# Start-up of the two-layer kernel: host-packed small inputs, whole-row weight loads, and a new order of TensorE's set-up work

A Trainium2 kernel in raw Bass, reviewed for correctness before it was run.

## The reference

~~~python
import numpy as np
import jax
import jax.numpy as jnp
def _softmax(x, axis=-1):
    return jax.nn.softmax(x, axis=axis)
def _gelu(x):
    return jax.nn.gelu(x, approximate=True)
def _silu(x):
    return jax.nn.silu(x)
def _sigmoid(x):
    return jax.nn.sigmoid(x)
def _layernorm(x, axis=-1, eps=1e-05):
    m = jnp.mean(x, axis=axis, keepdims=True)
    v = jnp.var(x, axis=axis, keepdims=True)
    return (x - m) / jnp.sqrt(v + eps)
def _scatter_add(tgt, idx, src, axis=0):
    return tgt.at[idx].add(src)
def _segment_sum(src, seg, n):
    return jax.ops.segment_sum(src, seg, n)
kernel_name = 'mk_adaln_ffn_d2_seqx_r8_b0f2a8'
def setup_inputs(seed: int=0):
    np.random.seed(seed)
    _w = jnp.asarray
    def _rec_inputs():
        import jax
        import jax.numpy as jnp
        _rk = jax.random.key(seed)
        x = -7.109e-05 + 0.9999 * jax.random.normal(jax.random.fold_in(_rk, 1), (128, 32, 512), jnp.float32)
        _lenS = 32 - jax.random.randint(jax.random.fold_in(_rk, 7), (128,), 0, max(1, 32 // 4) + 1, jnp.int32)
        _lenS2 = 32 - jax.random.randint(jax.random.fold_in(_rk, 8), (128,), 0, max(1, 32 // 4) + 1, jnp.int32)
        itok_B_0_15 = jax.random.randint(jax.random.fold_in(_rk, 11), (128,), 0, 16, jnp.int32)
        itok_B_0_30 = jax.random.randint(jax.random.fold_in(_rk, 12), (128,), 0, 31, jnp.int32)
        return (x, itok_B_0_15, itok_B_0_30)
    x, itok_B_0_15, itok_B_0_30 = _rec_inputs()
    def _L0_cond_setup():
        import jax, jax.numpy as jnp
        import numpy as np
        B, C, T = (64, 32, 512)
        S, D = (16, 32)
        key = jax.random.key(seed)
        k1, k2, k3 = jax.random.split(key, 3)
        x = jax.random.normal(k1, (B, C, T), dtype=jnp.float32)
        condition = jax.random.randint(k2, (B,), 0, S, dtype=jnp.int64)
        bound = float(np.sqrt(6.0 / C))
        weights = jax.random.uniform(k3, (S, C, D), dtype=jnp.float32, minval=-bound, maxval=bound)
        return {'x': x, 'condition': condition, 'weights': weights}
    _L0_cond_all = _L0_cond_setup()
    _L0_cond_in = {k: v for k, v in _L0_cond_all.items() if k in ('weights',)}
    del _L0_cond_all
    def _L0_ffn_setup():
        import math
        import jax, jax.numpy as jnp
        import numpy as np
        SCALING = 16.0 / 32.0
        def real_fourier_orthogonal_multiply(c):
            n = c.shape[-1]
            sqrt_n = math.sqrt(n)
            pair_scale = math.sqrt(n / 2.0)
            max_f = (n - 1) // 2
            work = c.astype(jnp.float32)
            dc = (work[..., 0] * sqrt_n)[..., None].astype(jnp.complex64)
            cos = work[..., 1:1 + 2 * max_f:2] * pair_scale
            sin = work[..., 2:2 + 2 * max_f:2] * pair_scale
            mid = (cos - 1j * sin).astype(jnp.complex64)
            parts = [dc, mid]
            if n % 2 == 0:
                parts.append((work[..., -1] * sqrt_n)[..., None].astype(jnp.complex64))
            spectrum = jnp.concatenate(parts, axis=-1)
            return jnp.fft.irfft(spectrum, n=n, axis=-1).astype(c.dtype)
        key = jax.random.key(seed)
        ks = jax.random.split(key, 9)
        B, S, D_in, D_out, R0, R1, E = (4, 256, 512, 512, 32, 8, 3)
        x = jax.random.normal(ks[0], (B, S, D_in), dtype=jnp.float32)
        W_base = jax.random.normal(ks[1], (D_out, D_in), dtype=jnp.float32) * 0.02
        b_base = jax.random.normal(ks[2], (D_out,), dtype=jnp.float32) * 0.02
        enc0 = jax.random.normal(ks[3], (R0, D_in), dtype=jnp.float32) * 0.02
        enc1 = jax.random.normal(ks[4], (R1, D_in), dtype=jnp.float32) * 0.02
        coefs0 = jax.random.normal(ks[5], (E, D_out, R0), dtype=jnp.float32) * 0.02
        coefs1 = jax.random.normal(ks[6], (E, D_out, R1), dtype=jnp.float32) * 0.02
        mask0 = jax.random.randint(ks[7], (E, D_out, R0), 0, 2).astype(bool)
        mask1 = jax.random.randint(ks[8], (E, D_out, R1), 0, 2).astype(bool)
        return dict(x=x, W_base=W_base, b_base=b_base, enc0=enc0, enc1=enc1, coefs0=coefs0, coefs1=coefs1, mask0=mask0, mask1=mask1)
    _L0_ffn_all = _L0_ffn_setup()
    _L0_ffn_in = {k: v for k, v in _L0_ffn_all.items() if k in ('W_base', 'b_base', 'enc0', 'enc1', 'coefs0', 'coefs1', 'mask0', 'mask1')}
    del _L0_ffn_all
    def _L1_cond_setup():
        import jax, jax.numpy as jnp
        import numpy as np
        B, C, D, T, S = (64, 32, 32, 512, 32)
        key = jax.random.key(seed)
        k1, k2, k3 = jax.random.split(key, 3)
        x = jax.random.normal(k1, (B, C, T), dtype=jnp.float32)
        subjects = jax.random.randint(k2, (B,), 0, S, dtype=jnp.int64)
        weights = jax.random.normal(k3, (S, C, D), dtype=jnp.float32) * (1.0 / np.sqrt(C))
        return {'x': x, 'subjects': subjects, 'weights': weights}
    _L1_cond_all = _L1_cond_setup()
    _L1_cond_in = {k: v for k, v in _L1_cond_all.items() if k in ('weights',)}
    del _L1_cond_all
    def _L1_ffn_setup():
        import jax, jax.numpy as jnp
        import numpy as np
        import math
        IN_DIM = 512
        FEATURES = 512
        BATCH, SEQ = (8, 256)
        key = jax.random.key(seed)
        kx, kk = jax.random.split(key)
        x = jax.random.normal(kx, (BATCH, SEQ, IN_DIM), dtype=jnp.float32)
        kernel = jax.random.randint(kk, (IN_DIM, FEATURES), 0, 2) > 0
        scale = jnp.asarray(1.0 / math.sqrt(IN_DIM), dtype=jnp.float32)
        return {'x': x, 'kernel': kernel, 'scale': scale}
    _L1_ffn_all = _L1_ffn_setup()
    _L1_ffn_in = {k: v for k, v in _L1_ffn_all.items() if k in ('kernel', 'scale')}
    del _L1_ffn_all
    return {'x': x, 'itok_B_0_15': itok_B_0_15, 'itok_B_0_30': itok_B_0_30, 'L0_cond_weights': _L0_cond_in['weights'], 'L0_ffn_W_base': _L0_ffn_in['W_base'], 'L0_ffn_b_base': _L0_ffn_in['b_base'], 'L0_ffn_enc0': _L0_ffn_in['enc0'], 'L0_ffn_enc1': _L0_ffn_in['enc1'], 'L0_ffn_coefs0': _L0_ffn_in['coefs0'], 'L0_ffn_coefs1': _L0_ffn_in['coefs1'], 'L0_ffn_mask0': _L0_ffn_in['mask0'], 'L0_ffn_mask1': _L0_ffn_in['mask1'], 'L1_cond_weights': _L1_cond_in['weights'], 'L1_ffn_kernel': _L1_ffn_in['kernel'], 'L1_ffn_scale': _L1_ffn_in['scale']}
def reference(x, itok_B_0_15, itok_B_0_30, L0_cond_weights, L0_ffn_W_base, L0_ffn_b_base, L0_ffn_enc0, L0_ffn_enc1, L0_ffn_coefs0, L0_ffn_coefs1, L0_ffn_mask0, L0_ffn_mask1, L1_cond_weights, L1_ffn_kernel, L1_ffn_scale):
    import jax
    import jax.numpy as jnp
    def _L0_cond_ref(x, condition, weights):
        import jax, jax.numpy as jnp
        import numpy as np
        B, C, T = (64, 32, 512)
        S, D = (16, 32)
        W = weights[condition]
        return jnp.einsum('bct,bcd->bdt', x, W)
    def _L0_ffn_ref(x, W_base, b_base, enc0, enc1, coefs0, coefs1, mask0, mask1):
        import math
        import jax, jax.numpy as jnp
        import numpy as np
        SCALING = 16.0 / 32.0
        def real_fourier_orthogonal_multiply(c):
            n = c.shape[-1]
            sqrt_n = math.sqrt(n)
            pair_scale = math.sqrt(n / 2.0)
            max_f = (n - 1) // 2
            work = c.astype(jnp.float32)
            dc = (work[..., 0] * sqrt_n)[..., None].astype(jnp.complex64)
            cos = work[..., 1:1 + 2 * max_f:2] * pair_scale
            sin = work[..., 2:2 + 2 * max_f:2] * pair_scale
            mid = (cos - 1j * sin).astype(jnp.complex64)
            parts = [dc, mid]
            if n % 2 == 0:
                parts.append((work[..., -1] * sqrt_n)[..., None].astype(jnp.complex64))
            spectrum = jnp.concatenate(parts, axis=-1)
            return jnp.fft.irfft(spectrum, n=n, axis=-1).astype(c.dtype)
        base = jnp.einsum('bsd,od->bso', x, W_base) + b_base
        e0 = jnp.einsum('bsd,rd->bsr', x, enc0)
        e1 = jnp.einsum('bsd,rd->bsr', x, enc1)
        w0 = coefs0 * mask0.astype(coefs0.dtype)
        w1 = coefs1 * mask1.astype(coefs1.dtype)
        decoded = jnp.einsum('bsr,eor->ebso', e0, w0) + jnp.einsum('bsr,eor->ebso', e1, w1)
        transformed = real_fourier_orthogonal_multiply(decoded)
        update = transformed.sum(axis=0)
        return base + update * SCALING
    def _L1_cond_ref(x, subjects, weights):
        import jax, jax.numpy as jnp
        import numpy as np
        B, C, D, T, S = (64, 32, 32, 512, 32)
        w = weights[subjects]
        return jnp.einsum('bct,bcd->bdt', x, w)
    def _L1_ffn_ref(x, kernel, scale):
        import jax, jax.numpy as jnp
        import numpy as np
        import math
        IN_DIM = 512
        FEATURES = 512
        BATCH, SEQ = (8, 256)
        w = kernel.astype(x.dtype) * 2.0 - 1.0
        return scale * jnp.einsum('bsi,if->bsf', x, w)
    x = x + _L0_ffn_ref(_L0_cond_ref(x, itok_B_0_15, L0_cond_weights), L0_ffn_W_base, L0_ffn_b_base, L0_ffn_enc0, L0_ffn_enc1, L0_ffn_coefs0, L0_ffn_coefs1, L0_ffn_mask0, L0_ffn_mask1)
    x = x + _L1_ffn_ref(_L1_cond_ref(x, itok_B_0_30, L1_cond_weights), L1_ffn_kernel, L1_ffn_scale)
    return x
_drawn_inputs = setup_inputs
def setup_inputs(seed=0):
    import zlib
    import numpy as np
    out = dict(_drawn_inputs(seed))
    spreads = {}
    factors = {'L0_ffn_b_base': 3.453, 'L0_ffn_enc1': 3.061, 'L0_ffn_coefs1': 3.163}
    for name, (base, spread) in spreads.items():
        noise = np.random.default_rng([zlib.crc32(name.encode()), seed]).standard_normal(out[name].shape)
        drawn = base * np.exp(spread * noise) if base else spread * noise
        out[name] = jnp.asarray(drawn.astype(out[name].dtype))
    for name, factor in factors.items():
        out[name] = (out[name] * factor).astype(out[name].dtype)
    return out
~~~

## The kernel before

This version passed the check below.

~~~python
from contextlib import ExitStack
import numpy as np
import concourse.bass as bass
from concourse import mybir
from concourse.bass import IndirectOffsetOnAxis
P = 128
SAMPLES, C, T = 128, 32, 512
PER_TILE = P // C
TILES = SAMPLES // PER_TILE
CHUNKS = T // P
KINDS0, KINDS1 = 16, 32
EXPERTS, R0, R1 = 3, 32, 8
R = R0 + R1
HALF = T // 2 + 1
SCALING = 16.0 / 32.0
LAYERS = 2
RING = 3
FIRST_MIX = 2
MIDDLE = TILES - 2
def fourier_basis():
    t = np.arange(HALF, dtype=np.float64)
    f = np.empty((T, HALF), np.float64)
    f[0] = 1.0 / np.sqrt(T)
    for k in range(1, (T - 1) // 2 + 1):
        angle = 2.0 * np.pi * ((k * t) % T) / T
        f[2 * k - 1] = np.sqrt(2.0 / T) * np.cos(angle)
        f[2 * k] = np.sqrt(2.0 / T) * np.sin(angle)
        f[2 * k, t * 2 % T == 0] = 0.0
    f[T - 1] = np.where(t % 2 == 0, 1.0, -1.0) / np.sqrt(T)
    return np.ascontiguousarray(f.reshape(P, CHUNKS // 2, 2, HALF).transpose(2, 0, 1, 3).astype(np.float32))
def build(nc, x, kind0, kind1, mix0, w_base, b_base, enc0, enc1, coefs0, coefs1, mask0, mask1,
          mix1, sign_bits, scale, basis, out):
    f32, f32r, u8 = mybir.dt.float32, mybir.dt.float32r, mybir.dt.uint8
    i32, u32 = mybir.dt.int32, mybir.dt.uint32
    ALU, ACT = mybir.AluOpType, mybir.ActivationFunctionType
    bf16 = mybir.dt.bfloat16
    x_tiles = x.rearrange("(n s) c t -> n (s c) t", s=PER_TILE)
    out_tiles = out.rearrange("(n s) c t -> n (s c) t", s=PER_TILE)
    mix_rows = [mix.rearrange("k c d -> (k c) d") for mix in (mix0, mix1)]
    ctx = ExitStack()
    with ctx:
        def sb(name, shape, dt):
            return ctx.enter_context(nc.sbuf_tensor(name, shape, dt))
        def bank(name):
            return ctx.enter_context(nc.psum_tensor(name, [P, T], f32))
        def sem(name):
            return ctx.enter_context(nc.semaphore(name))
        kinds = sb("kinds", [P, LAYERS, SAMPLES], i32)
        channel = sb("channel", [P, 1], i32)
        partition = sb("partition", [P, 1], i32)
        row_of = sb("row_of", [P, TILES, LAYERS], i32)
        row_now = sb("row_now", [P, RING, LAYERS], i32)
        gathered = sb("gathered", [P, RING, LAYERS, C], f32)
        blocks = sb("blocks", [P, RING, LAYERS, P], f32)
        idle = sb("idle", [P, T], bf16)
        w_sb = sb("w_sb", [P, CHUNKS, T], f32)
        basis_sb = sb("basis_sb", [P, 2, CHUNKS // 2, HALF], f32)
        coefs_sb = sb("coefs_sb", [P, EXPERTS, CHUNKS * R], f32)
        masks_sb = sb("masks_sb", [P, EXPERTS, CHUNKS * R], u8)
        masked = sb("masked", [P, EXPERTS, CHUNKS * R], f32)
        pair = sb("pair", [P, CHUNKS * R], f32)
        decode = sb("decode", [P, CHUNKS, P], f32)
        enc_sb = sb("enc_sb", [P, T], f32)
        odd_part = sb("odd_part", [P, HALF], f32)
        mirrored = sb("mirrored", [P, HALF], f32)
        constant2 = sb("constant2", [P, 1], f32)
        spectrum = sb("spectrum", [P, T], f32)
        bits_sb = sb("bits_sb", [P, CHUNKS, T], u8)
        a_high = sb("a_high", [P, CHUNKS, T], f32r)
        a_low = sb("a_low", [P, CHUNKS, T], f32r)
        b_sign = sb("b_sign", [P, CHUNKS, T], f32r)
        ident = sb("ident", [P, P], f32)
        bias = sb("bias", [P, T], f32)
        scale_sb = sb("scale_sb", [P, 1], f32)
        warm = sb("warm", [P, 1], f32)
        x_in = sb("x_in", [P, RING, T], f32)
        x1 = sb("x1", [P, RING, T], f32)
        y0_high = sb("y0_high", [P, T], f32r)
        y0_low = sb("y0_low", [P, T], f32r)
        y1_high = sb("y1_high", [P, T], f32r)
        y1_low = sb("y1_low", [P, T], f32r)
        y0_ps, y1_ps, f0_ps, f1_ps = bank("y0_ps"), bank("y1_ps"), bank("f0_ps"), bank("f1_ps")
        a_ps = [bank(f"a_ps{k}") for k in range(CHUNKS)]
        halves = [slice(half * T // 2, (half + 1) * T // 2) for half in range(2)]
        end_ps = [a_ps[half][:, 0:T // 2] for half in range(2)]
        mirror_sides = [slice(0, HALF), slice(HALF, T)]
        odd_ps, even_ps = y1_ps[:, 0:HALF], f1_ps[:, 0:HALF]
        kinds_loaded, partition_ready, channel_ready, row_of_ready = (
            sem("kinds_loaded"), sem("partition_ready"), sem("channel_ready"), sem("row_of_ready"))
        blocks_zero, idle_zero = sem("blocks_zero"), sem("idle_zero")
        w_loaded = [sem(f"w_loaded{half}") for half in range(2)]
        basis_loaded = [sem(f"basis_loaded{parity}") for parity in range(2)]
        coefs_loaded, masks_loaded = sem("coefs_loaded"), sem("masks_loaded")
        enc_loaded, bits_loaded, bias_loaded, scale_loaded = (
            sem("enc_loaded"), sem("bits_loaded"), sem("bias_loaded"), sem("scale_loaded"))
        ident_zero, ident_ready = sem("ident_zero"), sem("ident_ready")
        masked_ready, pair_ready, decode_ready = sem("masked_ready"), sem("pair_ready"), sem("decode_ready")
        enc_zero, decode_zero = sem("enc_zero"), sem("decode_zero")
        odd_done, even_done, odd_ready = sem("odd_done"), sem("even_done"), sem("odd_ready")
        constant_ready, mirrored_ready, spectrum_ready = sem("constant_ready"), sem("mirrored_ready"), sem("spectrum_ready")
        a_done, a_high_ready, a_low_ready, b_ready = sem("a_done"), sem("a_high_ready"), sem("a_low_ready"), sem("b_ready")
        x_loaded = [sem(f"x_loaded{s}") for s in range(RING)]
        stored = [sem(f"stored{s}") for s in range(RING)]
        rows_gathered = [sem(f"rows_gathered{s}") for s in range(RING)]
        rows_named = sem("rows_named")
        expanded = sem("expanded")
        ended = sem("ended")
        biased = sem("biased")
        mixed0, y0_high_ready, y0_low_ready, fed0, x1_ready = (
            sem("mixed0"), sem("y0_high_ready"), sem("y0_low_ready"), sem("fed0"), sem("x1_ready"))
        mixed1, y1_high_ready, y1_low_ready, fed1, out_ready = (
            sem("mixed1"), sem("y1_high_ready"), sem("y1_low_ready"), sem("fed1"), sem("out_ready"))
        block = ctx.enter_context(nc.Block())
        def load_w(queue, half):
            part = slice(half * T // 2, (half + 1) * T // 2)
            queue.dma_start(w_sb[:, :, part], w_base.rearrange("(c p) d -> p c d", p=P)[:, :, part]).then_inc(w_loaded[half], 16)
        @block.sync
        def _(sp):
            sp.dma_start(kinds[:, 0, :], kind0.partition_broadcast(P)).then_inc(kinds_loaded, 16)
            load_w(sp, 0)
            sp.dma_start(coefs_sb[:, :, CHUNKS * R0:], coefs1.rearrange("e (p q) r -> p e (q r)", q=CHUNKS)).then_inc(coefs_loaded, 16)
            sp.dma_start(basis_sb[:, 1], basis[1]).then_inc(basis_loaded[1], 16)
            sp.wait_ge(enc_zero, 1)
            sp.dma_start(enc_sb[0:R0, :], enc0).then_inc(enc_loaded, 16)
            sp.dma_start(enc_sb[R0:R, :], enc1).then_inc(enc_loaded, 16)
            sp.dma_start(bias[:, :], b_base.partition_broadcast(P)).then_inc(bias_loaded, 16)
            sp.dma_start(x_in[:, 1, :], x_tiles[1]).then_inc(x_loaded[1], 16)
            sp.dma_start(bits_sb[:, :, :], sign_bits.rearrange("(c p) f -> p c f", p=P)).then_inc(bits_loaded, 16)
            sp.dma_start(scale_sb[:, :], scale.partition_broadcast(P)).then_inc(scale_loaded, 16)
            sp.dma_start(x_in[:, 2, :], x_tiles[2]).then_inc(x_loaded[2], 16)
            def load(tile, slot):
                sp.wait_ge(mixed0, tile - RING + 1)
                sp.wait_ge(biased, tile - RING + 1)
                sp.dma_start(x_in[:, slot, :], x_tiles[bass.ds(tile, 1)].rearrange("a p t -> (a p) t")
                             ).then_inc(x_loaded[slot], 16)
            def store(tile, slot):
                sp.wait_ge(out_ready, tile + 1)
                sp.dma_start(out_tiles[bass.ds(tile, 1)].rearrange("a p t -> (a p) t"), x1[:, slot, :]
                             ).then_inc(stored[slot], 16)
            looped = (TILES - RING) // RING * RING
            with sp.Fori(0, looped, RING) as base:
                for u in range(RING):
                    load(base + u + RING, u)
                    store(base + u, u)
            for tile in range(looped, TILES - 1):
                if tile + RING < TILES:
                    load(tile + RING, tile % RING)
                store(tile, tile % RING)
            for half, columns in enumerate(halves):
                sp.wait_ge(out_ready, TILES + half)
                sp.dma_start(out_tiles[TILES - 1][:, columns], x1[:, (TILES - 1) % RING, columns]).then_inc(ended, 16)
            for slot in range(RING):
                sp.wait_ge(stored[slot], 16 * len(range(slot, TILES - 1, RING)))
            sp.wait_ge(ended, 32)
        @block.gpsimd
        def _(pool):
            pool.dma_start(masks_sb[:, :, 0:CHUNKS * R0], mask0.rearrange("e (p q) r -> p e (q r)", q=CHUNKS)).then_inc(masks_loaded, 16)
            pool.dma_start(masks_sb[:, :, CHUNKS * R0:], mask1.rearrange("e (p q) r -> p e (q r)", q=CHUNKS)).then_inc(masks_loaded, 16)
            nc.gpsimd.iota(partition[:, :], pattern=[[0, 1]], base=0, channel_multiplier=1).then_inc(partition_ready, 1)
            nc.gpsimd.memset(ident[:, :], 0.0).then_inc(ident_zero, 1)
            pool.wait_ge(ident_zero, 1)
            nc.gpsimd.affine_select(out=ident[:, :], in_=ident[:, :], compare_op=ALU.not_equal, fill=1.0, base=0,
                                    pattern=[[-1, P]], channel_multiplier=1).then_inc(ident_ready, 1)
            nc.gpsimd.memset(enc_sb[:, :], 0.0).then_inc(enc_zero, 1)
            def gather(rows, slot):
                for layer in range(LAYERS):
                    nc.gpsimd.indirect_dma_start(gathered[:, slot, layer, :], None, mix_rows[layer],
                                                 IndirectOffsetOnAxis(rows[:, layer:layer + 1].bitcast(u32), 0)
                                                 ).then_inc(rows_gathered[slot], 16)
            def add_bias(slot, turn):
                pool.wait_ge(x_loaded[slot], 16 * turn + 16)
                nc.gpsimd.tensor_tensor(out=x1[:, slot, :], in0=x_in[:, slot, :], in1=bias[:, :],
                                        op=ALU.add).then_inc(biased, 1)
            def name_rows(tile, slot):
                nc.gpsimd.tensor_copy(row_now[:, slot, :], row_of[:, bass.ds(tile, 1), :].rearrange("p a l -> p (a l)")
                                      ).then_inc(rows_named, 1)
            def prepare(tile, slot, turn, recycled=True, more=True):
                if more:
                    pool.wait_ge(expanded, PER_TILE * (tile + 1))
                    name_rows(tile + RING, slot)
                    pool.wait_ge(rows_named, tile + 1)
                if recycled:
                    pool.wait_ge(stored[slot], 16 * turn)
                add_bias(slot, turn)
                if more:
                    gather(row_now[:, slot, :], slot)
            pool.wait_ge(row_of_ready, PER_TILE)
            gather(row_of[:, 0, :], 0)
            for slot in range(1, RING):
                gather(row_of[:, slot, :], slot)
            pool.wait_ge(bias_loaded, 16)
            for slot in range(RING):
                prepare(slot, slot, 0, recycled=False)
            with pool.Fori(1, TILES // RING - 1) as turn:
                for slot in range(RING):
                    prepare(turn * RING + slot, slot, turn)
            for tile in range((TILES // RING - 1) * RING, TILES):
                prepare(tile, tile % RING, tile // RING, more=(tile + RING < TILES))
        @block.scalar
        def _(act):
            act.dma_start(kinds[:, 1, :], kind1.partition_broadcast(P)).then_inc(kinds_loaded, 16)
            act.dma_start(coefs_sb[:, :, 0:CHUNKS * R0], coefs0.rearrange("e (p q) r -> p e (q r)", q=CHUNKS)).then_inc(coefs_loaded, 16)
            act.dma_start(basis_sb[:, 0], basis[0]).then_inc(basis_loaded[0], 16)
            load_w(act, 1)
            act.dma_start(x_in[:, 0, :], x_tiles[0]).then_inc(x_loaded[0], 16)
            act.wait_ge(idle_zero, 1)
            nc.scalar.activation(warm[:, :], idle[:, 0:1], ACT.Copy)
            def expand(slot, turn):
                act.wait_ge(rows_gathered[slot], 16 * LAYERS * (turn + 1))
                for j in range(PER_TILE):
                    part = slice(j * C, (j + 1) * C)
                    nc.scalar.activation(blocks[part, slot, :, part], gathered[part, slot, :, :], ACT.Copy).then_inc(expanded, 1)
            act.wait_ge(odd_done, 1)
            nc.scalar.activation(odd_part[:, :], odd_ps, ACT.Copy, scale=SCALING).then_inc(odd_ready, 1)
            act.wait_ge(blocks_zero, 1)
            expand(0, 0)
            def high0(count):
                act.wait_ge(mixed0, count)
                nc.scalar.activation(y0_high[:, :], y0_ps[:, :], ACT.Copy).then_inc(y0_high_ready, 1)
            def high1(count):
                act.wait_ge(mixed1, count)
                nc.scalar.activation(y1_high[:, :], y1_ps[:, :], ACT.Copy).then_inc(y1_high_ready, 1)
            for k in range(CHUNKS):
                if k == FIRST_MIX:
                    high0(1)
                act.wait_ge(a_done, k + 1)
                nc.scalar.activation(a_high[:, k, :], a_ps[k][:, :], ACT.Copy).then_inc(a_high_ready, 1)
            expand(1, 0)
            expand(2, 0)
            high0(2)
            with act.Fori(0, MIDDLE // RING - 1) as turn:
                for u in range(RING):
                    high1(turn * RING + u + 1)
                    expand(u, turn + 1)
                    high0(turn * RING + u + 3)
            for tile in range(MIDDLE - RING, MIDDLE):
                high1(tile + 1)
                if tile + RING < TILES:
                    expand(tile % RING, tile // RING + 1)
                high0(tile + 3)
            high1(TILES - 1)
            high1(TILES)
        @block.vector
        def _(dve):
            nc.vector.memset(idle[:, :], 0.0).then_inc(idle_zero, 1)
            nc.vector.memset(blocks[:, :, :, :], 0.0).then_inc(blocks_zero, 1)
            nc.vector.memset(decode[:, :, :], 0.0).then_inc(decode_zero, 1)
            dve.wait_ge(partition_ready, 1)
            nc.vector.tensor_scalar(channel[:, :], partition[:, :], C - 1, None, ALU.bitwise_and).then_inc(channel_ready, 1)
            dve.wait_ge(channel_ready, 1)
            dve.wait_ge(kinds_loaded, 16 * LAYERS)
            for j in range(PER_TILE):
                part = slice(j * C, (j + 1) * C)
                nc.vector.tensor_scalar(row_of[part, :, :].rearrange("p n l -> p l n"), kinds[part, :, j::PER_TILE], float(C), channel[part, :],
                                        ALU.mult, ALU.add).then_inc(row_of_ready, 1)
            dve.wait_ge(coefs_loaded, 32)
            dve.wait_ge(masks_loaded, 32)
            nc.vector.tensor_tensor(out=masked[:, :, :], in0=coefs_sb[:, :, :], in1=masks_sb[:, :, :], op=ALU.mult).then_inc(masked_ready, 1)
            dve.wait_ge(masked_ready, 1)
            nc.vector.tensor_tensor(out=pair[:, :], in0=masked[:, 0, :], in1=masked[:, 1, :], op=ALU.add).then_inc(pair_ready, 1)
            dve.wait_ge(pair_ready, 1)
            dve.wait_ge(decode_zero, 1)
            for first, rank, at in ((0, R0, 0), (CHUNKS * R0, R1, R0)):
                part = slice(first, first + CHUNKS * rank)
                nc.vector.tensor_tensor(out=decode[:, :, at:at + rank], in0=pair[:, part].rearrange("p (q r) -> p q r", r=rank),
                                        in1=masked[:, 2, part].rearrange("p (q r) -> p q r", r=rank), op=ALU.add).then_inc(decode_ready, 1)
            dve.wait_ge(odd_ready, 1)
            nc.vector.tensor_scalar(constant2[:, :], odd_part[:, 0:1], 2.0, None, ALU.mult).then_inc(constant_ready, 1)
            dve.wait_ge(constant_ready, 1)
            nc.vector.tensor_scalar(mirrored[:, :], odd_part[:, :], -1.0, constant2[:, :], ALU.mult, ALU.add).then_inc(mirrored_ready, 1)
            dve.wait_ge(mirrored_ready, 1)
            dve.wait_ge(even_done, 1)
            nc.vector.scalar_tensor_tensor(out=spectrum[:, 0:HALF], in0=even_ps, scalar=SCALING, in1=odd_part[:, :],
                                           op0=ALU.mult, op1=ALU.add).then_inc(spectrum_ready, 1)
            nc.vector.scalar_tensor_tensor(out=spectrum[:, T - 1:HALF - 1:-1], in0=even_ps[:, 1:HALF - 1], scalar=SCALING,
                                           in1=mirrored[:, 1:HALF - 1], op0=ALU.mult, op1=ALU.add).then_inc(spectrum_ready, 1)
            def low0(count):
                dve.wait_ge(y0_high_ready, count)
                nc.vector.tensor_tensor(out=y0_low[:, :], in0=y0_ps[:, :], in1=y0_high[:, :].bitcast(f32),
                                        op=ALU.subtract).then_inc(y0_low_ready, 1)
            def low1(count):
                dve.wait_ge(y1_high_ready, count)
                nc.vector.tensor_tensor(out=y1_low[:, :], in0=y1_ps[:, :], in1=y1_high[:, :].bitcast(f32),
                                        op=ALU.subtract).then_inc(y1_low_ready, 1)
            def residual0(slot, count):
                dve.wait_ge(biased, count)
                dve.wait_ge(fed0, count)
                nc.vector.tensor_tensor(out=x1[:, slot, :], in0=f0_ps[:, :], in1=x1[:, slot, :],
                                        op=ALU.add).then_inc(x1_ready, 1)
            def residual1(slot, count):
                dve.wait_ge(fed1, count)
                nc.vector.scalar_tensor_tensor(out=x1[:, slot, :], in0=f1_ps[:, :], scalar=scale_sb[:, 0:1],
                                               in1=x1[:, slot, :], op0=ALU.mult, op1=ALU.add).then_inc(out_ready, 1)
            for k in range(CHUNKS):
                if k == FIRST_MIX:
                    low0(1)
                dve.wait_ge(a_high_ready, k + 1)
                nc.vector.tensor_tensor(out=a_low[:, k, :], in0=a_ps[k][:, :], in1=a_high[:, k, :].bitcast(f32),
                                        op=ALU.subtract).then_inc(a_low_ready, 1)
            residual0(0, 1)
            dve.wait_ge(bits_loaded, 16)
            nc.vector.tensor_scalar(b_sign[:, :, :], bits_sb[:, :, :], 2.0, -1.0, ALU.mult, ALU.add).then_inc(b_ready, 1)
            low0(2)
            dve.wait_ge(scale_loaded, 16)
            with dve.Fori(1, 1 + MIDDLE, RING) as base:
                for u in range(RING):
                    low1(base + u)
                    residual0((1 + u) % RING, base + u + 1)
                    low0(base + u + 2)
                    residual1(u, base + u)
            low1(TILES - 1)
            residual0((TILES - 1) % RING, TILES)
            dve.wait_ge(fed1, TILES - 1)
            low1(TILES)
            residual1((TILES - 2) % RING, TILES - 1)
            for half, columns in enumerate(halves):
                dve.wait_ge(fed1, TILES + half)
                nc.vector.scalar_tensor_tensor(out=x1[:, (TILES - 1) % RING, columns], in0=end_ps[half], scalar=scale_sb[:, 0:1],
                                               in1=x1[:, (TILES - 1) % RING, columns], op0=ALU.mult, op1=ALU.add).then_inc(out_ready, 1)
        @block.tensor
        def _(pe):
            pe.wait_ge(idle_zero, 1)
            def warm_up(count):
                for _ in range(count):
                    nc.tensor.matmul(f0_ps[:, :], idle[:, 0:P], idle[:, :], start=True, stop=True)
            def turn_w(half):
                pe.wait_ge(w_loaded[half], 16)
                for k in (2 * half, 2 * half + 1):
                    for c in range(CHUNKS):
                        nc.tensor.matmul(a_ps[k][:, c * P:(c + 1) * P], w_sb[:, c, k * P:(k + 1) * P], ident[:, :],
                                         start=(c == 0), stop=False, is_transpose=True, skip_group_check=True)
            warm_up(10)
            pe.wait_ge(ident_ready, 1)
            turn_w(0)
            warm_up(2)
            pe.wait_ge(decode_ready, 2)
            for parity, to, done in ((0, odd_ps, odd_done), (1, even_ps, even_done)):
                pe.wait_ge(basis_loaded[parity], 16)
                for n in range(CHUNKS // 2):
                    last = nc.tensor.matmul(to, decode[:, 2 * n + parity, :], basis_sb[:, parity, n, :],
                                            start=(n == 0), stop=(n == CHUNKS // 2 - 1))
                last.then_inc(done, 1)
            def mix(to, of, slot, layer):
                for k in range(CHUNKS):
                    last = nc.tensor.matmul(to[:, k * P:(k + 1) * P], of[:, k * P:(k + 1) * P],
                                            blocks[:, slot, layer, :], start=True, stop=True)
                return last
            def mix0_tile(tile, slot, turn):
                pe.wait_ge(x_loaded[slot], 16 * turn + 16)
                pe.wait_ge(expanded, PER_TILE * (tile + 1))
                mix(y0_ps, x_in[:, slot, :], slot, 0).then_inc(mixed0, 1)
            def mix1_tile(tile, slot):
                pe.wait_ge(x1_ready, tile + 1)
                mix(y1_ps, x1[:, slot, :], slot, 1).then_inc(mixed1, 1)
            def feed0(count, first=False):
                pe.wait_ge(y0_high_ready, count)
                def high(k):
                    if first:
                        pe.wait_ge(a_low_ready, k + 1)
                    for a in (a_high, a_low):
                        last = nc.tensor.matmul(f0_ps[:, :], y0_high[:, k * P:(k + 1) * P], a[:, k, :],
                                                start=(k == 0 and a is a_high), stop=(k == CHUNKS - 1 and a is a_low))
                    return last
                for k in range(CHUNKS - 1):
                    high(k)
                pe.wait_ge(y0_low_ready, count)
                if first:
                    pe.wait_ge(a_high_ready, CHUNKS)
                for k in range(CHUNKS):
                    nc.tensor.matmul(f0_ps[:, :], y0_low[:, k * P:(k + 1) * P], a_high[:, k, :], start=False, stop=False)
                high(CHUNKS - 1).then_inc(fed0, 1)
            def feed1_high(count, to=f1_ps[:, :], columns=slice(0, T)):
                pe.wait_ge(y1_high_ready, count)
                for k in range(CHUNKS):
                    nc.tensor.matmul(to, y1_high[:, k * P:(k + 1) * P], b_sign[:, k, columns], start=(k == 0), stop=False)
            def feed1_low(count, to=f1_ps[:, :], columns=slice(0, T)):
                pe.wait_ge(y1_low_ready, count)
                for k in range(CHUNKS):
                    last = nc.tensor.matmul(to, y1_low[:, k * P:(k + 1) * P], b_sign[:, k, columns],
                                            start=False, stop=(k == CHUNKS - 1))
                last.then_inc(fed1, 1)
            turn_w(1)
            pe.wait_ge(enc_loaded, 32)
            for k in range(CHUNKS):
                if k == FIRST_MIX:
                    mix0_tile(0, 0, 0)
                for n, columns in enumerate(mirror_sides if k == 0 else [slice(0, T)]):
                    if k == 0:
                        pe.wait_ge(spectrum_ready, n + 1)
                    last = nc.tensor.matmul(a_ps[k][:, columns], enc_sb[:, k * P:(k + 1) * P], spectrum[:, columns],
                                            start=False, stop=True, skip_group_check=True)
                last.then_inc(a_done, 1)
            feed0(1, first=True)
            mix0_tile(1, 1, 0)
            def step(tile, u, turn, first=False):
                mix1_tile(tile - 1, u % RING)
                feed0(tile + 1)
                mix0_tile(tile + 1, (u + 2) % RING, turn)
                if first:
                    pe.wait_ge(b_ready, 1)
                else:
                    pe.wait_ge(out_ready, tile - 1)
                feed1_high(tile)
                feed1_low(tile)
            for u in range(RING):
                step(1 + u, u, (2 + u) // RING, first=(u == 0))
            with pe.Fori(1, MIDDLE // RING) as turn:
                for u in range(RING):
                    step(turn * RING + 1 + u, u, turn + (2 + u) // RING)
            mix1_tile(TILES - 2, (TILES - 2) % RING)
            feed0(TILES)
            pe.wait_ge(out_ready, TILES - 2)
            feed1_high(TILES - 1)
            mix1_tile(TILES - 1, (TILES - 1) % RING)
            feed1_low(TILES - 1)
            for half in range(2):
                feed1_high(TILES, end_ps[half], halves[half])
            for half in range(2):
                feed1_low(TILES, end_ps[half], halves[half])
INPUTS = ["x", "itok_B_0_15", "itok_B_0_30", "L0_cond_weights", "L0_ffn_W_base", "L0_ffn_b_base", "L0_ffn_enc0",
          "L0_ffn_enc1", "L0_ffn_coefs0", "L0_ffn_coefs1", "L0_ffn_mask0", "L0_ffn_mask1", "L1_cond_weights",
          "L1_ffn_kernel", "L1_ffn_scale"]
def kernel(**inputs):
    import concourse.bacc as bacc
    from concourse.bass_utils import run_bass_kernel_spmd
    nc = bacc.Bacc("TRN2", target_bir_lowering=False, num_devices=1)
    arrays = {name: np.ascontiguousarray(inputs[name]) for name in INPUTS}
    arrays["fourier_basis"] = fourier_basis()
    args = [nc.dram_tensor(f"in_{name}", a.shape, mybir.dt.from_np(a.dtype), kind="ExternalInput").ap()
            for name, a in arrays.items()]
    out = nc.dram_tensor("out_x", (SAMPLES, C, T), mybir.dt.float32, kind="ExternalOutput").ap()
    build(nc, *args, out)
    result = run_bass_kernel_spmd(nc, [{f"in_{name}": a for name, a in arrays.items()}], core_ids=[0])
    return result.results[0]["out_x"]
~~~

## The change

The change shortens the start-up before the tile loop. The host packs the two kind vectors, the two encoders, the coefficient sets and the mask sets into one array each, already laid out by partition, so each arrives in a single contiguous DMA and the row indices come from one VectorE instruction. The base weight is split by row chunk rather than by column, so each half loads as whole rows. TensorE runs the Fourier matmuls as soon as `decode` is ready and transposes the weight afterwards, with warm-up matmuls covering the earlier wait.

~~~diff
--- before.py
+++ after.py
@@ -27,9 +27,9 @@
         f[2 * k] = np.sqrt(2.0 / T) * np.sin(angle)
         f[2 * k, t * 2 % T == 0] = 0.0
     f[T - 1] = np.where(t % 2 == 0, 1.0, -1.0) / np.sqrt(T)
     return np.ascontiguousarray(f.reshape(P, CHUNKS // 2, 2, HALF).transpose(2, 0, 1, 3).astype(np.float32))
-def build(nc, x, kind0, kind1, mix0, w_base, b_base, enc0, enc1, coefs0, coefs1, mask0, mask1,
+def build(nc, x, kinds_in, mix0, w_base, b_base, enc, coefs, masks,
           mix1, sign_bits, scale, basis, out):
     f32, f32r, u8 = mybir.dt.float32, mybir.dt.float32r, mybir.dt.uint8
     i32, u32 = mybir.dt.int32, mybir.dt.uint32
     ALU, ACT = mybir.AluOpType, mybir.ActivationFunctionType
@@ -44,9 +44,9 @@
         def bank(name):
             return ctx.enter_context(nc.psum_tensor(name, [P, T], f32))
         def sem(name):
             return ctx.enter_context(nc.semaphore(name))
-        kinds = sb("kinds", [P, LAYERS, SAMPLES], i32)
+        kinds = sb("kinds", [P, TILES, LAYERS], i32)
         channel = sb("channel", [P, 1], i32)
         partition = sb("partition", [P, 1], i32)
         row_of = sb("row_of", [P, TILES, LAYERS], i32)
         row_now = sb("row_now", [P, RING, LAYERS], i32)
@@ -111,19 +111,17 @@
         mixed1, y1_high_ready, y1_low_ready, fed1, out_ready = (
             sem("mixed1"), sem("y1_high_ready"), sem("y1_low_ready"), sem("fed1"), sem("out_ready"))
         block = ctx.enter_context(nc.Block())
         def load_w(queue, half):
-            part = slice(half * T // 2, (half + 1) * T // 2)
-            queue.dma_start(w_sb[:, :, part], w_base.rearrange("(c p) d -> p c d", p=P)[:, :, part]).then_inc(w_loaded[half], 16)
+            part = slice(2 * half, 2 * half + 2)
+            queue.dma_start(w_sb[:, part, :], w_base.rearrange("(c p) d -> p c d", p=P)[:, part, :]).then_inc(w_loaded[half], 16)
         @block.sync
         def _(sp):
-            sp.dma_start(kinds[:, 0, :], kind0.partition_broadcast(P)).then_inc(kinds_loaded, 16)
+            sp.dma_start(coefs_sb[:, :, :], coefs).then_inc(coefs_loaded, 16)
+            sp.dma_start(basis_sb[:, 1], basis[1]).then_inc(basis_loaded[1], 16)
             load_w(sp, 0)
-            sp.dma_start(coefs_sb[:, :, CHUNKS * R0:], coefs1.rearrange("e (p q) r -> p e (q r)", q=CHUNKS)).then_inc(coefs_loaded, 16)
-            sp.dma_start(basis_sb[:, 1], basis[1]).then_inc(basis_loaded[1], 16)
             sp.wait_ge(enc_zero, 1)
-            sp.dma_start(enc_sb[0:R0, :], enc0).then_inc(enc_loaded, 16)
-            sp.dma_start(enc_sb[R0:R, :], enc1).then_inc(enc_loaded, 16)
+            sp.dma_start(enc_sb[0:R, :], enc).then_inc(enc_loaded, 16)
             sp.dma_start(bias[:, :], b_base.partition_broadcast(P)).then_inc(bias_loaded, 16)
             sp.dma_start(x_in[:, 1, :], x_tiles[1]).then_inc(x_loaded[1], 16)
             sp.dma_start(bits_sb[:, :, :], sign_bits.rearrange("(c p) f -> p c f", p=P)).then_inc(bits_loaded, 16)
             sp.dma_start(scale_sb[:, :], scale.partition_broadcast(P)).then_inc(scale_loaded, 16)
@@ -153,10 +151,8 @@
                 sp.wait_ge(stored[slot], 16 * len(range(slot, TILES - 1, RING)))
             sp.wait_ge(ended, 32)
         @block.gpsimd
         def _(pool):
-            pool.dma_start(masks_sb[:, :, 0:CHUNKS * R0], mask0.rearrange("e (p q) r -> p e (q r)", q=CHUNKS)).then_inc(masks_loaded, 16)
-            pool.dma_start(masks_sb[:, :, CHUNKS * R0:], mask1.rearrange("e (p q) r -> p e (q r)", q=CHUNKS)).then_inc(masks_loaded, 16)
             nc.gpsimd.iota(partition[:, :], pattern=[[0, 1]], base=0, channel_multiplier=1).then_inc(partition_ready, 1)
             nc.gpsimd.memset(ident[:, :], 0.0).then_inc(ident_zero, 1)
             pool.wait_ge(ident_zero, 1)
             nc.gpsimd.affine_select(out=ident[:, :], in_=ident[:, :], compare_op=ALU.not_equal, fill=1.0, base=0,
@@ -183,9 +179,9 @@
                     pool.wait_ge(stored[slot], 16 * turn)
                 add_bias(slot, turn)
                 if more:
                     gather(row_now[:, slot, :], slot)
-            pool.wait_ge(row_of_ready, PER_TILE)
+            pool.wait_ge(row_of_ready, 1)
             gather(row_of[:, 0, :], 0)
             for slot in range(1, RING):
                 gather(row_of[:, slot, :], slot)
             pool.wait_ge(bias_loaded, 16)
@@ -197,10 +193,10 @@
             for tile in range((TILES // RING - 1) * RING, TILES):
                 prepare(tile, tile % RING, tile // RING, more=(tile + RING < TILES))
         @block.scalar
         def _(act):
-            act.dma_start(kinds[:, 1, :], kind1.partition_broadcast(P)).then_inc(kinds_loaded, 16)
-            act.dma_start(coefs_sb[:, :, 0:CHUNKS * R0], coefs0.rearrange("e (p q) r -> p e (q r)", q=CHUNKS)).then_inc(coefs_loaded, 16)
+            act.dma_start(kinds[:, :, :], kinds_in).then_inc(kinds_loaded, 16)
+            act.dma_start(masks_sb[:, :, :], masks).then_inc(masks_loaded, 16)
             act.dma_start(basis_sb[:, 0], basis[0]).then_inc(basis_loaded[0], 16)
             load_w(act, 1)
             act.dma_start(x_in[:, 0, :], x_tiles[0]).then_inc(x_loaded[0], 16)
             act.wait_ge(idle_zero, 1)
@@ -247,15 +243,12 @@
             nc.vector.memset(decode[:, :, :], 0.0).then_inc(decode_zero, 1)
             dve.wait_ge(partition_ready, 1)
             nc.vector.tensor_scalar(channel[:, :], partition[:, :], C - 1, None, ALU.bitwise_and).then_inc(channel_ready, 1)
             dve.wait_ge(channel_ready, 1)
-            dve.wait_ge(kinds_loaded, 16 * LAYERS)
-            for j in range(PER_TILE):
-                part = slice(j * C, (j + 1) * C)
-                nc.vector.tensor_scalar(row_of[part, :, :].rearrange("p n l -> p l n"), kinds[part, :, j::PER_TILE], float(C), channel[part, :],
-                                        ALU.mult, ALU.add).then_inc(row_of_ready, 1)
-            dve.wait_ge(coefs_loaded, 32)
-            dve.wait_ge(masks_loaded, 32)
+            dve.wait_ge(kinds_loaded, 16)
+            nc.vector.tensor_scalar(row_of[:, :, :], kinds[:, :, :], float(C), channel[:, :], ALU.mult, ALU.add).then_inc(row_of_ready, 1)
+            dve.wait_ge(coefs_loaded, 16)
+            dve.wait_ge(masks_loaded, 16)
             nc.vector.tensor_tensor(out=masked[:, :, :], in0=coefs_sb[:, :, :], in1=masks_sb[:, :, :], op=ALU.mult).then_inc(masked_ready, 1)
             dve.wait_ge(masked_ready, 1)
             nc.vector.tensor_tensor(out=pair[:, :], in0=masked[:, 0, :], in1=masked[:, 1, :], op=ALU.add).then_inc(pair_ready, 1)
             dve.wait_ge(pair_ready, 1)
@@ -324,16 +317,13 @@
                 for _ in range(count):
                     nc.tensor.matmul(f0_ps[:, :], idle[:, 0:P], idle[:, :], start=True, stop=True)
             def turn_w(half):
                 pe.wait_ge(w_loaded[half], 16)
-                for k in (2 * half, 2 * half + 1):
-                    for c in range(CHUNKS):
+                for k in range(CHUNKS):
+                    for c in (2 * half, 2 * half + 1):
                         nc.tensor.matmul(a_ps[k][:, c * P:(c + 1) * P], w_sb[:, c, k * P:(k + 1) * P], ident[:, :],
                                          start=(c == 0), stop=False, is_transpose=True, skip_group_check=True)
-            warm_up(10)
-            pe.wait_ge(ident_ready, 1)
-            turn_w(0)
-            warm_up(2)
+            warm_up(18)
             pe.wait_ge(decode_ready, 2)
             for parity, to, done in ((0, odd_ps, odd_done), (1, even_ps, even_done)):
                 pe.wait_ge(basis_loaded[parity], 16)
                 for n in range(CHUNKS // 2):
@@ -378,10 +368,12 @@
                 for k in range(CHUNKS):
                     last = nc.tensor.matmul(to, y1_low[:, k * P:(k + 1) * P], b_sign[:, k, columns],
                                             start=False, stop=(k == CHUNKS - 1))
                 last.then_inc(fed1, 1)
+            pe.wait_ge(ident_ready, 1)
+            turn_w(0)
             turn_w(1)
-            pe.wait_ge(enc_loaded, 32)
+            pe.wait_ge(enc_loaded, 16)
             for k in range(CHUNKS):
                 if k == FIRST_MIX:
                     mix0_tile(0, 0, 0)
                 for n, columns in enumerate(mirror_sides if k == 0 else [slice(0, T)]):
@@ -416,15 +408,24 @@
             for half in range(2):
                 feed1_high(TILES, end_ps[half], halves[half])
             for half in range(2):
                 feed1_low(TILES, end_ps[half], halves[half])
-INPUTS = ["x", "itok_B_0_15", "itok_B_0_30", "L0_cond_weights", "L0_ffn_W_base", "L0_ffn_b_base", "L0_ffn_enc0",
-          "L0_ffn_enc1", "L0_ffn_coefs0", "L0_ffn_coefs1", "L0_ffn_mask0", "L0_ffn_mask1", "L1_cond_weights",
-          "L1_ffn_kernel", "L1_ffn_scale"]
+INPUTS = ["x", "kinds", "L0_cond_weights", "L0_ffn_W_base", "L0_ffn_b_base", "enc", "coefs", "masks",
+          "L1_cond_weights", "L1_ffn_kernel", "L1_ffn_scale"]
+def by_partition(per_rank0, per_rank1):
+    sides = [np.asarray(a).reshape(EXPERTS, P, -1) for a in (per_rank0, per_rank1)]
+    return np.concatenate(sides, axis=2).transpose(1, 0, 2)
+def kinds_by_partition(kind0, kind1):
+    both = np.stack([np.asarray(k).reshape(TILES, PER_TILE) for k in (kind0, kind1)], axis=2)
+    return np.repeat(both.transpose(1, 0, 2), C, axis=0)
 def kernel(**inputs):
     import concourse.bacc as bacc
     from concourse.bass_utils import run_bass_kernel_spmd
     nc = bacc.Bacc("TRN2", target_bir_lowering=False, num_devices=1)
+    inputs["kinds"] = kinds_by_partition(inputs["itok_B_0_15"], inputs["itok_B_0_30"])
+    inputs["enc"] = np.concatenate([inputs["L0_ffn_enc0"], inputs["L0_ffn_enc1"]])
+    inputs["coefs"] = by_partition(inputs["L0_ffn_coefs0"], inputs["L0_ffn_coefs1"])
+    inputs["masks"] = by_partition(inputs["L0_ffn_mask0"], inputs["L0_ffn_mask1"])
     arrays = {name: np.ascontiguousarray(inputs[name]) for name in INPUTS}
     arrays["fourier_basis"] = fourier_basis()
     args = [nc.dram_tensor(f"in_{name}", a.shape, mybir.dt.from_np(a.dtype), kind="ExternalInput").ap()
             for name, a in arrays.items()]
~~~

## The check

The check is the build for the chip, then a run in the instruction-level simulator with its race detector on. The run must end, and the outputs must be finite and agree with the reference within bounds. The ways it can end:

A. it passes
B. a data race: two accesses to the same memory (SBUF, PSUM or DRAM) that nothing orders, a PSUM bank conflict among them
C. a semaphore race: a wait that different increments can meet, or an increment or clear that is not ordered with a wait and can change what the wait sees
D. deadlock or hang: instructions wait on each other for ever, whether the build finds the cycle, the simulator stops, or the run times out
E. NaN or inf turns up in an output or on the way
F. wrong values: finite, but they differ from the reference by more than the check allows
G. a read of memory that was never written or still holds another tile's data, or an access out of bounds
H. the build refuses the kernel: no space, an operand or instruction that the hardware rules do not allow, or a check of the builder such as low-precision accumulation
I. the chip stops the program with an error

## The review, before the run

**Semaphore counts after merging the loads.** Each merged load is now one DMA worth 16.
- `kinds_loaded`: one increment on the scalar queue, against `dve.wait_ge(kinds_loaded, 16)`.
- `coefs_loaded` and `masks_loaded`: one each, both waited at 16.
- `enc_loaded`: one, against `pe.wait_ge(enc_loaded, 16)`.
- `row_of_ready`: one VectorE increment, against `pool.wait_ge(row_of_ready, 1)`.

No wait keeps an old total of 32 or `PER_TILE`. Each of these semaphores has a single producer, so different increments cannot meet one wait.

**Host layouts.**
- `kinds_by_partition` stacks to (32, 4, 2), transposes to (4, 32, 2) and repeats 32 times along axis 0. Partition `32*j + c` therefore holds `kind[4*n + j]`, which the old `j::PER_TILE` slice gave. The largest index is 31·32 + 31 = 1023, exact in fp32.
- `by_partition` reshapes (3, 512, 32) to (3, 128, 128) and (3, 512, 8) to (3, 128, 32), then joins them to (128, 3, 160). That equals the old `"e (p q) r -> p e (q r)"` with rank 0 in columns 0–127 and rank 1 from `CHUNKS * R0`, where the `decode` additions read them.
- `enc` is 32 + 8 rows and lands in `enc_sb[0:R, :]`, R = 40. Rows 40–127 stay zero, because the memset zeroes all of `enc_sb` and the DMA writes only `enc_sb[0:R, :]`; the SP queue waits `enc_zero` before the DMA, so the memset cannot overwrite the loaded rows.
- `INPUTS` plus the basis matches the new `build` signature argument by argument.

**Masks moved from the gpsimd queue to the scalar queue.** The Trainium skill's DMA page restricts dtype casts to gpsimd-issued DMAs, so a bool-to-uint8 cast here would be refused. `sign_bits` is also bool and was already loaded into the u8 tile `bits_sb` from `nc.sync` in the passing version. The same conversion rule therefore gives matching dtypes.

**Weight halves.** `load_w(half)` now fills `w_sb[:, part, :]` for chunks `2*half` and `2*half + 1`. `turn_w(half)` waits `w_loaded[half]` and reads exactly `c in (2 * half, 2 * half + 1)`. The two DMAs write disjoint chunks.

**PSUM bits in `a_ps`, the place that deserves the least trust.** The group for each bank is now split over two calls. `turn_w(0)` starts bank k with `start=(c == 0)`, clearing the whole bank, then writes columns 128–255. `turn_w(1)` writes columns 256–511 with start false onto clear bits, so it overwrites. No other `start` touches these banks in between. The transposes are fp32, so they set the bits as before, and the `enc_sb`/`spectrum` matmuls add. `turn_w(1)` precedes every accumulation, so no late clear destroys a sum. Each bank sees c = 0, 1, 2, 3 in order, as it did before.

**New TensorE order.** The 18 warm-ups write only `f0_ps`, and `feed0` later restarts that bank on the same engine. The Fourier matmuls use `y1_ps` and `f1_ps`, while `turn_w` uses `a_ps`. ScalarE reading `odd_ps` therefore shares no bank with the transposes. `y1_ps` is rewritten only after `x1_ready`, and `f1_ps` only after `b_ready`; both follow the VectorE reads of the spectrum stage. `pe.wait_ge(ident_ready, 1)` still precedes the first use of `ident`.

**Deadlock.** TensorE waits `decode_ready`. VectorE reaches that from loads, `partition_ready` and its own memsets, none of which needs TensorE. GpSimd reaches `ident_ready` and `enc_zero` before its wait on `row_of_ready`. ScalarE waits `odd_done`, which now comes earlier relative to the transposes. `expand(0, 0)` needs the gathers, which need only `row_of`. There is no cycle.

**Index instruction.** One `tensor_scalar` covers all 128 partitions with `channel[:, :]`. `channel_ready` and `kinds_loaded` are both waited. Its operator and dtypes are those the build accepted before, and it writes all of `row_of`.

**Steady loop.** Ring slots, `stored`, `biased`, `expanded` and the loop bounds are untouched. SBUF use falls slightly because `kinds` shrinks.

Chances: A 0.94, B 0.015, C 0.005, D 0.01, E 0.003, F 0.012, G 0.005, H 0.009, I 0.001.

Forecast: A

## The result

The version passed the check. It also gave the right result on a Trainium2 chip.

## Why

The simulator run with its race detector found nothing, and the chip gave the right result. The previous version passed the same check, so only the changed lines need a reason.

**PSUM flags in `a_ps`.** This was the riskiest place, because `skip_group_check=True` is set and the flags are what execute. Bank k starts once, through `start=(c == 0)` in `turn_w(0)`. Columns 0–255 are written there and columns 256–511 in `turn_w(1)`, where the bits are clear and the transpose simply overwrites. After that all columns have their bits set, and the `enc_sb`/`spectrum` matmuls with `start=False` add to them.

The Trainium skill's PSUM page says that a starting matmul clears the bits of the whole bank on the quadrants it writes, but not the data. Had the flag been written `start=(c == 2 * half)`, the second call would have cleared the bits of columns 0–255. The encoder matmul would then have overwritten the base weight there: finite, wrong values (not run).

**Load halves against transpose halves.** `load_w` fills `w_sb[:, part, :]` with `part = slice(2 * half, 2 * half + 2)`, and `turn_w(half)` reads `c in (2 * half, 2 * half + 1)` after `w_loaded[half]`. Had the old loop over `k in (2 * half, 2 * half + 1)` with every `c` stayed, the first call would have read chunks 2 and 3 under the wrong semaphore (not run).

**Counts.** `kinds_loaded`, `coefs_loaded`, `masks_loaded` and `enc_loaded` each receive 16 from one DMA and are waited at 16. `row_of_ready` receives 1 and is waited at 1. Keeping `PER_TILE` there would have left GpSimd waiting for 4 while VectorE increments once. No gather would start, so `expand` on ScalarE and `mix0_tile` on TensorE would never get past their waits (not run).

**Layouts.** `np.repeat(both.transpose(1, 0, 2), C, axis=0)` puts sample `4*n + j` on partitions 32j to 32j + 31. `channel` supplies the row within the kind, and the kinds are drawn up to 30, so `kinds * 32 + channel` is at most 991. `by_partition` joins rank 32 in columns 0–127 and rank 8 in columns 128–159, where the `decode` additions look for them. Partition `p` holds output rows 4p to 4p + 3, the `(p q)` order, as before.

**Order of TensorE's work.** `decode_ready` comes from VectorE, which needs three loads, GpSimd's first instruction and its own memsets, and nothing from TensorE. In code order GpSimd increments `ident_ready` and `enc_zero` before it waits on `row_of_ready`. TensorE waits for `ident_ready` before its first use of `ident`. The new order therefore closes no cycle.

While ScalarE and VectorE read `odd_ps` and `even_ps`, the transposes write only `a_ps`. All eight banks are distinct: four named ones and four in `a_ps`. TensorE also waits for both `spectrum_ready` counts long before it writes `y1_ps` or `f1_ps` again.

**Mask queue.** The masks moved from the gpsimd queue to the scalar queue, where no cast is allowed. The build accepted this, so no cast was involved. `sign_bits`, also boolean, already went through the sync queue.

No run with one of these parts left out is shown, so the slips above follow from the code and the rules alone. No timing is shown either, so whether start-up became shorter is open.

## On a chip

A simulator pass alone leaves open whether silicon keeps PSUM's written-bits as this split group needs; the skill's PSUM page describes them on trn2 as one per quadrant and column, which suits outputs that use all 128 partitions. Here the chip run gave the right result, so that doubt is closed for the run made, while nothing shown says how results vary from run to run or what time was saved.

## The review in hindsight

The forecast was right. The step that decided it was following the bits of one `a_ps` bank through both calls of `turn_w` and seeing that `start=(c == 0)` fires only in the first, before any accumulation. Comparing every merged DMA's increment with its wait closed the hangs that a stale count would cause; the deadlock paragraph covered the new order.

Two sentences are loose. The review gives 1023 as the largest index, but `itok_B_0_30` is drawn up to 30, so it is 991. It also says of `y1_ps` and `f1_ps` that their rewrites "follow the VectorE reads of the spectrum stage". `odd_ps`, which lies in `y1_ps`, is read by ScalarE in the `odd_part` activation. What protects it is the chain from that activation's `odd_ready` through VectorE to `spectrum_ready`, on which TensorE waits directly. The conclusion stands, but the reader engine and the `spectrum_ready` wait should have been named.

## What to carry to other kernels

When several loads are merged into one, compare every wait on their semaphores with the new total, and follow the host's packing index by index to the slice that reads it. When an accumulation group in PSUM is split over two calls, check that the clearing flag fires once per bank and 32-partition quadrant written, before any partial result there has to survive, because the chip reports no error for a late clear. When set-up work is reordered on one engine, list what each moved wait depends on and confirm that none of it needs work which that engine issues only after the wait.
